# A change to a kernel

A Trainium2 kernel in Tile for eight cores. Each change is traced through the code before it is run; then its result is given, and at the end why.

## The inputs

From the reference program:

~~~python
kernel_name = 'mk_adaln_d1_jaxref_r8_b4ba29'
~~~

The reference program's inputs, by name, type and shape, before any split over the cores:

~~~text
L0_attn_u: bfloat16 [1, 2048, 128]
L0_attn_log_A: bfloat16 [128]
L0_attn_W_B: bfloat16 [128, 128]
L0_attn_b_B: bfloat16 [128]
L0_attn_W_C: bfloat16 [128, 128]
L0_attn_b_C: bfloat16 [128]
L0_attn_W_D: bfloat16 [128, 128]
L0_attn_b_D: bfloat16 [128]
L0_attn_log_dt: bfloat16 [1]
L0_ffn_router_w: bfloat16 [160, 128]
L0_ffn_expert_bias: bfloat16 [160]
L0_ffn_w_gate: bfloat16 [160, 64, 128]
L0_ffn_w_down: bfloat16 [160, 128, 64]
L0_ffn_w_gate_shared: bfloat16 [64, 128]
L0_ffn_w_down_shared: bfloat16 [128, 64]
L0_c: bfloat16 [1, 128]
L0_wmod: bfloat16 [128, 768]
~~~

## The kernel

This version passes the check below.

~~~python
import numpy as np
import concourse.bass as bass
from concourse import mybir
BF = mybir.dt.bfloat16
F32 = mybir.dt.float32
AF = mybir.ActivationFunctionType
ALU = mybir.AluOpType
RG = [list(range(8))]
EPS = 1e-5
SHARD = ("core_a", "core_b", "hbm")
def input_shard_spec():
    return {"L0_attn_u": (None, SHARD, None), "L0_ffn_w_gate": (None, SHARD, None)}
def bc(ap, n):
    return ap.unsqueeze(1).broadcast_to([ap.shape[0], n, ap.shape[1]])
def carry_table():
    t = np.zeros((8, 16), np.float32)
    for c in range(8):
        for j in range(8):
            t[c, j] = 256 * max(c - 1 - j, 0)
            t[c, 8 + j] = 1.0 if j < c else 0.0
    return np.ascontiguousarray(np.broadcast_to(t[:, None, :], (8, 128, 16))).reshape(8 * 128, 16)
def kernel(tc, ins, outs):
    nc = tc.nc
    table = nc.inline_tensor(carry_table(), name="carry_table")
    with (
        tc.sbuf_pool(name="w", bufs=1) as w,
        tc.sbuf_pool(name="hp", bufs=7) as hp,
        tc.psum_pool(name="ap", bufs=1) as accp,
        tc.manual_schedule(),
    ):
        body(tc, nc, ins, outs[0], table, w, hp, accp)
def body(tc, nc, ins, out, table, w, hp, accp):
    V, S, T, G, D = nc.vector, nc.scalar, nc.tensor, nc.gpsimd, nc.sync
    WG, WD = ins["L0_ffn_w_gate"], ins["L0_ffn_w_down"]
    al = w.tile([128, 8, 1], F32, name="al")
    wgT = [w.tile([128, 8, 2, 128], BF, name="wgT%d" % k) for k in range(4)]
    rem = w.tile([128, 8, 4, 128], BF, name="rem")
    S.preload_act_table_set("natural_log_exp_and_others")
    pid = S.partition_id()
    x = w.tile([128, 2, 128], BF, name="x")
    D.dma_start(out=x[:], in_=ins["L0_attn_u"][0].rearrange("(p j) d -> p j d", j=2))
    cols = w.tile([128, 5], BF, name="cols")
    D.dma_start(out=cols[:, 0:1], in_=ins["L0_c"][0:1, :].rearrange("a d -> d a"))
    wmod = w.tile([128, 768], BF, name="wmod")
    D.dma_start(out=wmod[:], in_=ins["L0_wmod"][:, :])
    wB = w.tile([128, 128], BF, name="wB")
    D.dma_start(out=wB[:], in_=ins["L0_attn_W_B"][:, :])
    wC = w.tile([128, 128], BF, name="wC")
    D.dma_start(out=wC[:], in_=ins["L0_attn_W_C"][:, :])
    wD = w.tile([128, 128], BF, name="wD")
    D.dma_start(out=wD[:], in_=ins["L0_attn_W_D"][:, :])
    wgl = w.tile([128, 10, 128], BF, name="wgl")
    D.dma_start(out=wgl[:, 0:8, :], in_=WG[0:128])
    wd = w.tile([128, 128, 64], BF, name="wd")
    cuts = [5 * q for q in range(8)] + [40 + 8 * q for q in range(12)]
    for a, b in zip(cuts, cuts[1:]):
        D.dma_start(out=wd[:, a:b, :], in_=WD[0:128, a:b, :])
    D.dma_start(out=wgl[:, 8:10, :], in_=WG[128:160].rearrange("e (g s) h -> (e g) s h", s=2))
    ctab = w.tile([128, 16], F32, name="ctab")
    S.dma_start(out=ctab[:], in_=table[bass.ds(pid * 128, 128), :])
    rows = w.tile([1, 320], BF, name="rows")
    identf = w.tile([128, 128], F32, name="identf")
    G.memset(identf[:], 0.0)
    G.affine_select(out=identf[:], in_=identf[:], compare_op=ALU.not_equal, fill=1.0, base=0,
                    pattern=[[-1, 128]], channel_multiplier=1)
    G.dma_start(out=cols[:, 2:3], in_=ins["L0_attn_log_A"][:].unsqueeze(1))
    G.dma_start(out=cols[:, 1:2], in_=ins["L0_attn_log_dt"][:].unsqueeze(0).broadcast_to([128, 1]))
    G.dma_start(out=rows[0:1, 0:128], in_=ins["L0_attn_b_B"][:].unsqueeze(0))
    G.dma_start(out=rows[0:1, 160:320], in_=ins["L0_ffn_expert_bias"][:].unsqueeze(0))
    G.dma_start(out=cols[:, 3:4], in_=ins["L0_attn_b_C"][:].unsqueeze(1))
    G.dma_start(out=cols[:, 4:5], in_=ins["L0_attn_b_D"][:].unsqueeze(1))
    iota = w.tile([128, 256], F32, name="iota")
    G.iota(iota[:], pattern=[[1, 256]], base=1, channel_multiplier=0, allow_small_or_imprecise_dtypes=True)
    rw = w.tile([80, 2, 128], BF, name="rw")
    G.dma_start(out=rw[:], in_=ins["L0_ffn_router_w"][:, :].rearrange("(p j) h -> p j h", j=2))
    wgs = w.tile([64, 128], BF, name="wgs")
    G.dma_start(out=wgs[:], in_=ins["L0_ffn_w_gate_shared"][:, :])
    wds = w.tile([128, 64], BF, name="wds")
    G.dma_start(out=wds[:], in_=ins["L0_ffn_w_down_shared"][:, :])
    onesb = w.tile([128, 256], BF, name="onesb")
    V.memset(onesb[:], 1.0)
    eps = w.tile([128, 1], F32, name="eps")
    V.memset(eps[:], EPS)
    onesf = w.tile([128, 128], F32, name="onesf")
    V.memset(onesf[:], 1.0)
    identb = w.tile([128, 128], BF, name="identb")
    V.tensor_copy(out=identb[:], in_=identf[:])
    y = [accp.tile([128, 128], F32, tag="AB"[j], name="y%d" % j) for j in range(2)]
    def stats(src, tag):
        st = w.tile([128, 2, 6], F32, name="st" + tag)
        mv = w.tile([128, 2, 2], F32, name="mv" + tag)
        for j in range(2):
            V.bn_stats(out=st[:, j, :], in_=src[j])
        for j in range(2):
            V.bn_aggr(out=mv[:, j, :], in_=st[:, j, :])
        rs = w.tile([128, 2], F32, name="rs" + tag)
        S.activation(rs[:], mv[:, :, 1], AF.Ln, bias=eps[:])
        S.activation(rs[:], rs[:], AF.Exp, scale=-0.5)
        return mv, rs
    def normalize(src, dst, mv, rs, tag):
        nm = w.tile([128, 1], F32, name="nm" + tag)
        V.scalar_tensor_tensor(out=nm[:], in0=mv[:, 1, 0:1], scalar=-1.0, in1=rs[:, 1:2], op0=ALU.mult, op1=ALU.mult)
        S.activation(dst[1][:], src[1], AF.Identity, bias=nm[:], scale=rs[:, 1:2])
        V.tensor_scalar(out=dst[0][:], in0=src[0], scalar1=mv[:, 0, 0:1], scalar2=rs[:, 0:1],
                        op0=ALU.subtract, op1=ALU.mult)
    early = tc.collective(replica_groups=RG, shared_outs=[al[:], rem[:]] + [t[:] for t in wgT], sems=6)
    cc = early.__enter__()
    with tc.psum_pool(name="pp", bufs=1) as pp:
        warm = pp.tile([128, 128], F32, tag="p5", name="warm")
        def keep_warm(n):
            for _ in range(n):
                T.matmul(warm[:], lhsT=onesb[:, 0:128], rhs=onesb[:, 0:128], start=True, stop=True)
        keep_warm(27)
        silf = w.tile([128, 1], F32, name="silf")
        S.activation(silf[:], cols[:, 0:1], AF.Exp, scale=-1.0)
        mv1, rs1 = stats([x[:, 0, :], x[:, 1, :]], "1")
        V.tensor_scalar(out=silf[:], in0=silf[:], scalar1=1.0, scalar2=None, op0=ALU.add)
        V.reciprocal(out=silf[:], in_=silf[:])
        sil = w.tile([128, 2], BF, name="sil")
        V.tensor_tensor(out=sil[:, 0:1], in0=silf[:], in1=cols[:, 0:1], op=ALU.mult)
        V.scalar_tensor_tensor(out=sil[:, 1:2], in0=silf[:], scalar=cols[:, 0:1], in1=sil[:, 0:1],
                               op0=ALU.mult, op1=ALU.subtract)
        xn = [w.tile([128, 128], F32, name="xn%d" % j) for j in range(2)]
        normalize([x[:, 0, :], x[:, 1, :]], xn, mv1, rs1, "1")
        modp = pp.tile([128, 6, 2], F32, tag="p0", name="modp")
        for k in range(6):
            T.matmul(modp[:, k, :], lhsT=wmod[:, k * 128:(k + 1) * 128], rhs=sil[:], start=True, stop=True)
        mod = w.tile([128, 6], F32, name="mod")
        V.tensor_reduce(out=mod[:], in_=modp[:], axis=mybir.AxisListType.X, op=ALU.add)
        sa, ca, ga, sb, cb, gb = (mod[:, k:k + 1] for k in range(6))
        V.tensor_scalar(out=mod[:, 1::3], in0=mod[:, 1::3], scalar1=1.0, scalar2=None, op0=ALU.add)
        wbt = pp.tile([128, 128], BF, tag="p1", name="wbt")
        T.transpose(wbt[:], wB[:], identb[:])
        wBT = w.tile([128, 128], BF, name="wBT")
        S.copy(out=wBT[:], in_=wbt[:])
        tx = []
        for j in range(2):
            tx.append(pp.tile([128, 128], F32, tag="p%d" % (2 + j), name="tx"))
            T.transpose(tx[j][:], xn[j][:], identf[:])
        dtA = w.tile([128, 2], F32, name="dtA")
        S.activation(dtA[:], cols[:, 1:3], AF.Exp)
        hT = w.tile([128, 256], BF, name="hT")
        V.tensor_scalar(out=hT[:, 0::2], in0=tx[0][:], scalar1=ca, scalar2=sa, op0=ALU.mult, op1=ALU.add)
        S.activation(hT[:, 1::2], tx[1][:], AF.Identity, bias=sa, scale=ca)
        nega = w.tile([128, 1], F32, name="nega")
        V.scalar_tensor_tensor(out=nega[:], in0=dtA[:, 0:1], scalar=-1.0, in1=dtA[:, 1:2], op0=ALU.mult, op1=ALU.mult)
        abar = w.tile([128, 1], F32, name="abar")
        S.activation(abar[:], nega[:], AF.Exp)
        keep_warm(2)
        bu = pp.tile([128, 256], F32, tag="p4", name="bu")
        T.matmul(bu[:], lhsT=rows[0:1, 0:128], rhs=onesb[0:1, :], start=True, stop=False)
        T.matmul(bu[:], lhsT=wBT[:], rhs=hT[:], start=False, stop=True)
        sg = w.tile([128, 2], F32, name="sg")
        gab = mod[:, 2::3]
        V.tensor_scalar(out=sg[:], in0=gab, scalar1=0.0, scalar2=2.0, op0=ALU.is_ge, op1=ALU.mult)
        V.scalar_tensor_tensor(out=gab, in0=gab, scalar=-1.0, in1=gab, op0=ALU.mult, op1=ALU.max)
        V.tensor_scalar(out=gab, in0=gab, scalar1=0.25, scalar2=None, op0=ALU.max)
        V.scalar_tensor_tensor(out=gab, in0=sg[:], scalar=-1.0, in1=gab, op0=ALU.add, op1=ALU.mult)
        bsum = w.tile([128, 1], F32, name="bsum")
        G.tensor_tensor(out=bsum[:], in0=cols[:, 3:4], in1=cols[:, 4:5], op=ALU.add)
        diag = w.tile([128, 128], F32, name="diag")
        G.tensor_scalar(out=diag[:], in0=identf[:], scalar1=bsum[:], scalar2=ga, op0=ALU.mult, op1=ALU.mult)
        xs = w.tile([128, 256], F32, name="xs")
        V.tensor_tensor_scan(out=xs[:], data0=abar[:].broadcast_to([128, 256]), data1=bu[:], initial=0.0,
                             op0=ALU.mult, op1=ALU.add)
        inc = cc.remote_dma_broadcast_einops(al[:], xs[:, 255:256], remote_sem=cc.sems[0], repeat="R p f -> S p R f")
        wT = w.tile([128, 8, 128], BF, name="wT")
        rT = w.tile([128, 4, 128], BF, name="rT")
        def flip(tag, k0):
            tp = pp.tile([128, 4, 128], BF, tag=tag, name="tp")
            for k in range(4):
                T.transpose(tp[:, k, :], wgl[:, k0 + k, :], identb[:])
            S.copy(out=wT[:, k0:k0 + 4, :], in_=tp[:])
        def send(k):
            return cc.remote_dma_broadcast_einops(
                wgT[k][:].rearrange("p r s e -> p r (s e)"), wT[:, 2 * k:2 * k + 2, :].rearrange("p s e -> p (s e)"),
                remote_sem=cc.sems[1 + k], repeat="R p f -> S p R f")
        wCs = w.tile([128, 128], F32, name="wCs")
        V.tensor_scalar(out=wCs[:], in0=wC[:], scalar1=ga, scalar2=dtA[:, 0:1], op0=ALU.mult, op1=ALU.mult)
        wDs = w.tile([128, 128], BF, name="wDs")
        V.tensor_scalar(out=wDs[:], in0=wD[:], scalar1=ga, scalar2=None, op0=ALU.mult)
        apow = w.tile([128, 256], F32, name="apow")
        coef = w.tile([128, 8], F32, name="coef")
        S.activation(apow[:], iota[:], AF.Exp, scale=nega[:])
        S.activation(coef[:], ctab[:, 0:8], AF.Exp, scale=nega[:])
        V.tensor_tensor(out=coef[:], in0=coef[:], in1=ctab[:, 8:16], op=ALU.mult)
        for j in range(2):
            T.matmul(y[j][:], lhsT=identb[:], rhs=x[:, j, :], start=True, stop=False)
        flip("p0", 0)
        flip("p4", 4)
        incs = [send(0), send(1)]
        tcf = pp.tile([128, 128], F32, tag="p2", name="tcf")
        T.transpose(tcf[:], wCs[:], identf[:])
        tdb = pp.tile([128, 128], BF, tag="p3", name="tdb")
        T.transpose(tdb[:], wDs[:], identb[:])
        wCT = w.tile([128, 128], F32, name="wCT")
        V.tensor_copy(out=wCT[:], in_=tcf[:])
        wDT = w.tile([128, 128], BF, name="wDT")
        V.tensor_copy(out=wDT[:], in_=tdb[:])
        for j in range(2):
            T.matmul(y[j][:], lhsT=onesf[:], rhs=diag[:], start=False, stop=False)
        for j in range(2):
            T.matmul(y[j][:], lhsT=xs[:, j::2], rhs=wCT[:], start=False, stop=False)
            T.matmul(y[j][:], lhsT=hT[:, j::2], rhs=wDT[:], start=False, stop=False)
        gbi = w.tile([128, 1], F32, name="gbi")
        V.reciprocal(out=gbi[:], in_=gb)
        dgs = w.tile([128, 2, 128], F32, name="dgs")
        G.tensor_scalar(out=dgs[:, 0, :], in0=identf[:], scalar1=gb, scalar2=None, op0=ALU.mult)
        G.tensor_scalar(out=dgs[:, 1, :], in0=identf[:], scalar1=gbi[:], scalar2=None, op0=ALU.mult)
        cc.wait_inc(cc.sems[0], inc, acquire=[al[:]])
        carry = w.tile([128, 1], F32, name="carry")
        cj = w.tile([128, 8], F32, name="cj")
        V.scalar_tensor_tensor(out=cj[:], in0=al[:, :, 0], scalar=1.0, in1=coef[:], op0=ALU.mult, op1=ALU.mult,
                               accum_out=carry[:])
        wcc = w.tile([128, 128], F32, name="wcc")
        V.tensor_scalar(out=wcc[:], in0=wCT[:], scalar1=carry[:], scalar2=None, op0=ALU.mult)
        for j in range(2):
            T.matmul(y[j][:], lhsT=apow[:, j::2], rhs=wcc[:], start=False, stop=True)
        ts = pp.tile([128, 512], BF, tag="p1", name="ts")
        for j in range(2):
            T.transpose(ts[:, 192 + 80 * j:272 + 80 * j], rw[:, j, :], identb[0:80, 0:80])
        T.transpose(ts[:, 0:64], wgs[:], identb[0:64, 0:64])
        T.transpose(ts[0:64, 64:192], wds[:], identb[:])
        wgsT = w.tile([128, 64], BF, name="wgsT")
        S.copy(out=wgsT[:], in_=ts[:, 0:64])
        wdsT = w.tile([64, 128], BF, name="wdsT")
        S.copy(out=wdsT[:], in_=ts[0:64, 64:192])
        mv2, rs2 = stats([y[0][:], y[1][:]], "2")
        gbp = pp.tile([128, 2, 128], F32, tag="p0", name="gbp")
        T.matmul(gbp[:].rearrange("p a b -> p (a b)"), lhsT=onesf[:], rhs=dgs[:].rearrange("p a b -> p (a b)"),
                 start=True, stop=True)
        keep_warm(8)
        rwT = w.tile([128, 160], F32, name="rwT")
        V.tensor_copy(out=rwT[:].rearrange("h (p j) -> h j p", j=2), in_=ts[:, 192:352].rearrange("h (j p) -> h j p", j=2))
        xn2 = [w.tile([128, 128], F32, name="xn2%d" % j) for j in range(2)]
        normalize([y[0][:], y[1][:]], xn2, mv2, rs2, "2")
        S.preload_act_table_set("sigmoid_and_others")
        h2f = w.tile([128, 256], F32, name="h2f")
        tx2 = []
        for j in range(2):
            tx2.append(pp.tile([128, 128], F32, tag="p%d" % (2 + j), name="tx2"))
            T.transpose(tx2[j][:], xn2[j][:], identf[:])
        for j in range(2):
            V.tensor_scalar(out=h2f[:, j * 128:(j + 1) * 128], in0=tx2[j][:], scalar1=cb, scalar2=sb,
                            op0=ALU.mult, op1=ALU.add)
        h2 = w.tile([128, 256], BF, name="h2")
        V.tensor_copy(out=h2[:], in_=h2f[:])
        lg = pp.tile([128, 2, 160], F32, tag="p5", name="lg")
        T.matmul(lg[:], lhsT=onesb[0:1, 0:128], rhs=bc(rows[0:1, 160:320], 2), start=True, stop=False)
        for j in range(2):
            T.matmul(lg[:, j, :], lhsT=h2f[:, j * 128:(j + 1) * 128], rhs=rwT[:], start=False, stop=(j == 1))
        pr = w.tile([128, 2, 160], F32, name="pr")
        S.activation(pr[:], lg[:], AF.Sigmoid)
        S.preload_act_table_set("silu_and_others")
        gbr = w.tile([128, 2, 128], F32, name="gbr")
        x1g = w.tile([128, 2, 128], F32, name="x1g")
        V.tensor_copy(out=gbr[:], in_=gbp[:])
        for j in range(2):
            V.tensor_tensor(out=x1g[:, j, :], in0=y[j][:], in1=gbr[:, 1, :], op=ALU.mult)
        for k in range(2):
            cc.wait_inc(cc.sems[1 + k], incs[k], acquire=[wgT[k][:]])
    with tc.psum_pool(name="zp", bufs=3, reuse_waits="tile") as zp:
        xa = w.tile([128, 8, 2, 128], BF, name="xa")
        groups = []
        for k in range(3):
            for q in range(4):
                tiles = [(wgT[k][:, r, s, :], wd[:, :, 8 * r + 2 * k + s]) for r in (2 * q, 2 * q + 1) for s in range(2)]
                groups.append((tiles, 0, 2, 0))
        for j in range(2):
            for q in range(2):
                tiles = [(wgT[3][:, r, s, :], wd[:, :, 8 * r + 6 + s]) for r in range(4 * q, 4 * q + 4) for s in range(2)]
                groups.append((tiles, j, j + 1, 0))
            for q in range(2):
                tiles = [(rem[:, r, s, :], rem[:, r, 2 + s, :]) for r in range(4 * q, 4 * q + 4) for s in range(2)]
                groups.append((tiles, j, j + 1, 1))
        n = len(groups)
        h1s, hws = {}, {}
        facc = {}
        cT = w.tile([128, 2, 256], BF, name="cT")
        def up(g):
            tiles, a, b, m = groups[g]
            z = zp.tile([128, 1024], F32, tag="z", name="z")
            wdt = 128 * (b - a)
            for k, (lhsT, _) in enumerate(tiles):
                T.matmul(z[:, k * wdt:(k + 1) * wdt], lhsT=lhsT, rhs=h2[:, a * 128:b * 128], start=True, stop=True)
            h1s[g] = hp.tile([128, 1024], BF, name="h1")
            S.activation(h1s[g][:], z[:], AF.Silu)
        def gate(g):
            tiles, a, b, m = groups[g]
            hws[g] = hp.tile([128, 1024], BF, name="hw")
            shape = "p (k t) -> p k t"
            V.tensor_tensor(out=hws[g][:].rearrange(shape, k=len(tiles)), in0=h1s[g][:].rearrange(shape, k=len(tiles)),
                            in1=bc(cT[:, m, a * 128:b * 128], len(tiles)), op=ALU.mult)
        def down(g):
            tiles, a, b, m = groups[g]
            for k, (_, rhs) in enumerate(tiles):
                for j in range(a, b):
                    c0 = (k * (b - a) + j - a) * 128
                    last = k == len(tiles) - 1 and g == (15 if j == 0 else 19)
                    T.matmul(facc[j][:], lhsT=hws[g][:, c0:c0 + 128], rhs=rhs, start=False, stop=last)
        zs = zp.tile([64, 256], F32, tag="z", name="zs")
        T.matmul(zs[:], lhsT=wgsT[:], rhs=h2[:], start=True, stop=True)
        hs = w.tile([64, 256], BF, name="hs")
        S.activation(hs[:], zs[:], AF.Silu)
        facc[0] = accp.tile([128, 128], F32, tag="A", name="facc0")
        T.matmul(facc[0][:], lhsT=identf[:], rhs=x1g[:, 0, :], start=True, stop=False)
        up(0)
        wdrl = w.tile([128, 32, 8], BF, name="wdrl")
        S.dma_start(out=wdrl[:], in_=WD[128:160, :, bass.ds(pid * 8, 8)].rearrange("e h i -> h e i"))
        up(1)
        up(2)
        T.matmul(facc[0][:], lhsT=hs[:, 0:128], rhs=wdsT[:], start=False, stop=False)
        mx = w.tile([128, 2, 8], F32, name="mx")
        zap = w.tile([128, 2, 160], F32, name="zap")
        for j in range(2):
            V.max(out=mx[:, j, :], in_=pr[:, j, :])
        for j in range(2):
            V.match_replace(out=zap[:, j, :], in_to_replace=mx[:, j, :], in_values=pr[:, j, :], imm_value=0.0)
        ssum = w.tile([128, 2], F32, name="ssum")
        V.tensor_reduce(out=ssum[:], in_=mx[:], axis=mybir.AxisListType.X, op=ALU.add)
        V.tensor_scalar(out=ssum[:], in0=ssum[:], scalar1=1e-9, scalar2=0.4, op0=ALU.add, op1=ALU.mult)
        tw = w.tile([128, 2, 160], F32, name="tw")
        V.tensor_tensor(out=tw[:, :, 0:128], in0=pr[:, :, 0:128], in1=zap[:, :, 0:128], op=ALU.subtract)
        G.tensor_tensor(out=tw[:, :, 128:160], in0=pr[:, :, 128:160], in1=zap[:, :, 128:160], op=ALU.subtract)
        V.reciprocal(out=ssum[:], in_=ssum[:])
        cx = w.tile([128, 2, 128], BF, name="cx")
        cxr = w.tile([128, 2, 32, 4], BF, name="cxr")
        ctp = accp.tile([128, 2, 128], BF, tag="B", name="ctp")
        for j in range(2):
            V.tensor_scalar(out=cx[:, j, :], in0=tw[:, j, 0:128], scalar1=ssum[:, j:j + 1], scalar2=None, op0=ALU.mult)
            T.transpose(ctp[:, j, :], cx[:, j, :], identb[:])
        V.tensor_copy(out=cT[:, 0, :], in_=ctp[:].rearrange("e j p -> e (j p)"))
        for j in range(2):
            G.tensor_scalar(out=cxr[:, j], in0=tw[:, j, 128:160].unsqueeze(2).broadcast_to([128, 32, 4]),
                            scalar1=ssum[:, j:j + 1], scalar2=None, op0=ALU.mult)
        incs += [send(2), send(3)]
        wdrp = w.tile([128, 2, 32, 4], BF, name="wdrp")
        G.tensor_copy(out=wdrp[:], in_=wdrl[:].rearrange("h e (g s) -> h s e g", s=2))
        facc[1] = accp.tile([128, 128], F32, tag="B", name="facc1")
        up(3)
        T.matmul(facc[1][:], lhsT=identf[:], rhs=x1g[:, 1, :], start=True, stop=False)
        T.matmul(facc[1][:], lhsT=hs[:, 128:256], rhs=wdsT[:], start=False, stop=False)
        ob = [w.tile([128, 128], BF, name="ob%d" % j) for j in range(2)]
        def finish(j):
            V.tensor_tensor(out=ob[j][:], in0=facc[j][:], in1=gbr[:, 0, :], op=ALU.mult)
            return cx2.remote_dma_broadcast_einops(xa[:, :, j, :], ob[j][:], remote_sem=cx2.sems[j], repeat="R p f -> S p R f")
        for g in range(n):
            if g == 4:
                tp2 = zp.tile([128, 4, 128], BF, tag="z", name="tp2")
                for k in range(2):
                    T.transpose(tp2[:, k, :], wgl[:, 8 + k, :], identb[:])
                for k in range(2):
                    T.transpose(tp2[:, 2 + k, :], wdrp[:, k, :, :].rearrange("h e g -> h (e g)"), identb[:])
                V.tensor_copy(out=rT[:], in_=tp2[:])
                incr = cc.remote_dma_broadcast_einops(
                    rem[:].rearrange("p r s e -> p r (s e)"), rT[:].rearrange("p s e -> p (s e)"), remote_sem=cc.sems[5],
                    repeat="R p f -> S p R f")
                for k in (2, 3):
                    cc.wait_inc(cc.sems[1 + k], incs[k], acquire=[wgT[k][:]])
                cc.wait_inc(cc.sems[5], incr, acquire=[rem[:]])
                early.__exit__(None, None, None)
            if g + 4 < n:
                up(g + 4)
            gate(g)
            if g == 8:
                ctr = zp.tile([128, 2, 128], BF, tag="z", name="ctr")
                for j in range(2):
                    T.transpose(ctr[:, j, :], cxr[:, j].rearrange("t e g -> t (e g)"), identb[:])
                V.tensor_copy(out=cT[:, 1, :], in_=ctr[:].rearrange("e j p -> e (j p)"))
            down(g)
            if g == 16:
                late = tc.collective(replica_groups=RG, shared_outs=[xa[:]], sems=2)
                cx2 = late.__enter__()
            if g == 17:
                inc2 = [finish(0)]
        inc2.append(finish(1))
        for j in range(2):
            cx2.wait_inc(cx2.sems[j], inc2[j], acquire=[xa[:, :, j, :]])
        late.__exit__(None, None, None)
        D.dma_start(out=out[0].rearrange("(r p j) d -> p r (j d)", r=8, p=128), in_=xa[:].rearrange("p r j d -> p r (j d)"))
~~~

## The check

Each version is built for the chip and then run in the instruction-level simulator with its race detector on. The run must end, and the outputs must be finite and agree with the reference within bounds. A version can fail by a data race, a semaphore race, a deadlock, NaN or inf, wrong values, a read of memory that it has not written, or a refusal by the build. The simulator fills memory that was never written with NaN and refuses most reads of bytes that still belong to an earlier tile. Tile gives a tile its slot at its first write; tiles of one tag take their slots in the order in which the code first writes them, while other ready work may be reordered; a deadlock over slots is found when the kernel is built.

## Change 1, to the kernel above

~~~diff
--- before.py
+++ after.py
@@ -52,10 +52,10 @@
     wgl = w.tile([128, 10, 128], BF, name="wgl")
     D.dma_start(out=wgl[:, 0:8, :], in_=WG[0:128])
     wd = w.tile([128, 128, 64], BF, name="wd")
-    cuts = [5 * q for q in range(8)] + [40 + 8 * q for q in range(12)]
-    for a, b in zip(cuts, cuts[1:]):
-        D.dma_start(out=wd[:, a:b, :], in_=WD[0:128, a:b, :])
-    D.dma_start(out=wgl[:, 8:10, :], in_=WG[128:160].rearrange("e (g s) h -> (e g) s h", s=2))
+    def load_wd(a, b):
+        for q in range(a, b):
+            D.dma_start(out=wd[:, 8 * q:8 * q + 8, :], in_=WD[0:128, 8 * q:8 * q + 8, :])
+    load_wd(0, 5)
     ctab = w.tile([128, 16], F32, name="ctab")
     S.dma_start(out=ctab[:], in_=table[bass.ds(pid * 128, 128), :])
     rows = w.tile([1, 320], BF, name="rows")
@@ -69,8 +69,9 @@
     G.dma_start(out=rows[0:1, 160:320], in_=ins["L0_ffn_expert_bias"][:].unsqueeze(0))
     G.dma_start(out=cols[:, 3:4], in_=ins["L0_attn_b_C"][:].unsqueeze(1))
     G.dma_start(out=cols[:, 4:5], in_=ins["L0_attn_b_D"][:].unsqueeze(1))
-    iota = w.tile([128, 256], F32, name="iota")
-    G.iota(iota[:], pattern=[[1, 256]], base=1, channel_multiplier=0, allow_small_or_imprecise_dtypes=True)
+    ramp = w.tile([128, 2, 256], F32, name="ramp")
+    G.iota(ramp[:, 1, :], pattern=[[-1, 256]], base=255, channel_multiplier=0, allow_small_or_imprecise_dtypes=True)
+    G.iota(ramp[:, 0, :], pattern=[[1, 256]], base=1, channel_multiplier=0, allow_small_or_imprecise_dtypes=True)
     rw = w.tile([80, 2, 128], BF, name="rw")
     G.dma_start(out=rw[:], in_=ins["L0_ffn_router_w"][:, :].rearrange("(p j) h -> p j h", j=2))
     wgs = w.tile([64, 128], BF, name="wgs")
@@ -140,10 +141,12 @@
         dtA = w.tile([128, 2], F32, name="dtA")
         S.activation(dtA[:], cols[:, 1:3], AF.Exp)
         hT = w.tile([128, 256], BF, name="hT")
+        nega = w.tile([128, 1], F32, name="nega")
+        V.scalar_tensor_tensor(out=nega[:], in0=dtA[:, 0:1], scalar=-1.0, in1=dtA[:, 1:2], op0=ALU.mult, op1=ALU.mult)
         V.tensor_scalar(out=hT[:, 0::2], in0=tx[0][:], scalar1=ca, scalar2=sa, op0=ALU.mult, op1=ALU.add)
         S.activation(hT[:, 1::2], tx[1][:], AF.Identity, bias=sa, scale=ca)
-        nega = w.tile([128, 1], F32, name="nega")
-        V.scalar_tensor_tensor(out=nega[:], in0=dtA[:, 0:1], scalar=-1.0, in1=dtA[:, 1:2], op0=ALU.mult, op1=ALU.mult)
+        apow = w.tile([128, 2, 256], F32, name="apow")
+        S.activation(apow[:, 1, :], ramp[:, 1, :], AF.Exp, scale=nega[:])
         abar = w.tile([128, 1], F32, name="abar")
         S.activation(abar[:], nega[:], AF.Exp)
         keep_warm(2)
@@ -161,9 +164,15 @@
         diag = w.tile([128, 128], F32, name="diag")
         G.tensor_scalar(out=diag[:], in0=identf[:], scalar1=bsum[:], scalar2=ga, op0=ALU.mult, op1=ALU.mult)
         xs = w.tile([128, 256], F32, name="xs")
+        last = w.tile([128, 1], F32, name="last")
+        V.scalar_tensor_tensor(out=xs[:], in0=bu[:], scalar=1.0, in1=apow[:, 1, :], op0=ALU.mult, op1=ALU.mult,
+                               accum_out=last[:])
+        inc = cc.remote_dma_broadcast_einops(al[:], last[:], remote_sem=cc.sems[0], repeat="R p f -> S p R f")
         V.tensor_tensor_scan(out=xs[:], data0=abar[:].broadcast_to([128, 256]), data1=bu[:], initial=0.0,
                              op0=ALU.mult, op1=ALU.add)
-        inc = cc.remote_dma_broadcast_einops(al[:], xs[:, 255:256], remote_sem=cc.sems[0], repeat="R p f -> S p R f")
+        gbv = w.tile([128, 2], F32, name="gbv")
+        V.reciprocal(out=gbv[:, 1:2], in_=gb)
+        V.tensor_copy(out=gbv[:, 0:1], in_=gb)
         wT = w.tile([128, 8, 128], BF, name="wT")
         rT = w.tile([128, 4, 128], BF, name="rT")
         def flip(tag, k0):
@@ -175,20 +184,17 @@
             return cc.remote_dma_broadcast_einops(
                 wgT[k][:].rearrange("p r s e -> p r (s e)"), wT[:, 2 * k:2 * k + 2, :].rearrange("p s e -> p (s e)"),
                 remote_sem=cc.sems[1 + k], repeat="R p f -> S p R f")
+        gd = w.tile([128, 1], F32, name="gd")
+        G.tensor_tensor(out=gd[:], in0=ga, in1=dtA[:, 0:1], op=ALU.mult)
         wCs = w.tile([128, 128], F32, name="wCs")
-        V.tensor_scalar(out=wCs[:], in0=wC[:], scalar1=ga, scalar2=dtA[:, 0:1], op0=ALU.mult, op1=ALU.mult)
+        S.activation(wCs[:], wC[:], AF.Copy, scale=gd[:])
         wDs = w.tile([128, 128], BF, name="wDs")
-        V.tensor_scalar(out=wDs[:], in0=wD[:], scalar1=ga, scalar2=None, op0=ALU.mult)
-        apow = w.tile([128, 256], F32, name="apow")
+        S.activation(wDs[:], wD[:], AF.Copy, scale=ga)
+        S.activation(apow[:, 0, :], ramp[:, 0, :], AF.Exp, scale=nega[:])
         coef = w.tile([128, 8], F32, name="coef")
-        S.activation(apow[:], iota[:], AF.Exp, scale=nega[:])
         S.activation(coef[:], ctab[:, 0:8], AF.Exp, scale=nega[:])
-        V.tensor_tensor(out=coef[:], in0=coef[:], in1=ctab[:, 8:16], op=ALU.mult)
         for j in range(2):
             T.matmul(y[j][:], lhsT=identb[:], rhs=x[:, j, :], start=True, stop=False)
-        flip("p0", 0)
-        flip("p4", 4)
-        incs = [send(0), send(1)]
         tcf = pp.tile([128, 128], F32, tag="p2", name="tcf")
         T.transpose(tcf[:], wCs[:], identf[:])
         tdb = pp.tile([128, 128], BF, tag="p3", name="tdb")
@@ -197,16 +203,21 @@
         V.tensor_copy(out=wCT[:], in_=tcf[:])
         wDT = w.tile([128, 128], BF, name="wDT")
         V.tensor_copy(out=wDT[:], in_=tdb[:])
+        V.tensor_tensor(out=coef[:], in0=coef[:], in1=ctab[:, 8:16], op=ALU.mult)
+        flip("p0", 0)
         for j in range(2):
             T.matmul(y[j][:], lhsT=onesf[:], rhs=diag[:], start=False, stop=False)
         for j in range(2):
             T.matmul(y[j][:], lhsT=xs[:, j::2], rhs=wCT[:], start=False, stop=False)
             T.matmul(y[j][:], lhsT=hT[:, j::2], rhs=wDT[:], start=False, stop=False)
-        gbi = w.tile([128, 1], F32, name="gbi")
-        V.reciprocal(out=gbi[:], in_=gb)
-        dgs = w.tile([128, 2, 128], F32, name="dgs")
-        G.tensor_scalar(out=dgs[:, 0, :], in0=identf[:], scalar1=gb, scalar2=None, op0=ALU.mult)
-        G.tensor_scalar(out=dgs[:, 1, :], in0=identf[:], scalar1=gbi[:], scalar2=None, op0=ALU.mult)
+        incs = [send(0)]
+        gbd = nc.dram_tensor("gbd", [2, 128], F32)
+        gbr = w.tile([128, 2, 128], F32, name="gbr")
+        G.dma_start(out=gbd[:, :].rearrange("a p -> p a"), in_=gbv[:])
+        G.dma_start(out=gbr[:], in_=gbd[:, :].unsqueeze(0).broadcast_to([128, 2, 128]))
+        G.memset(wd[0:1, 40:41, 0:1], 0.0)
+        load_wd(5, 16)
+        D.dma_start(out=wgl[:, 8:10, :], in_=WG[128:160].rearrange("e (g s) h -> (e g) s h", s=2))
         cc.wait_inc(cc.sems[0], inc, acquire=[al[:]])
         carry = w.tile([128, 1], F32, name="carry")
         cj = w.tile([128, 8], F32, name="cj")
@@ -215,67 +226,71 @@
         wcc = w.tile([128, 128], F32, name="wcc")
         V.tensor_scalar(out=wcc[:], in0=wCT[:], scalar1=carry[:], scalar2=None, op0=ALU.mult)
         for j in range(2):
-            T.matmul(y[j][:], lhsT=apow[:, j::2], rhs=wcc[:], start=False, stop=True)
+            T.matmul(y[j][:], lhsT=apow[:, 0, j::2], rhs=wcc[:], start=False, stop=True)
+        flip("p4", 4)
         ts = pp.tile([128, 512], BF, tag="p1", name="ts")
         for j in range(2):
             T.transpose(ts[:, 192 + 80 * j:272 + 80 * j], rw[:, j, :], identb[0:80, 0:80])
         T.transpose(ts[:, 0:64], wgs[:], identb[0:64, 0:64])
         T.transpose(ts[0:64, 64:192], wds[:], identb[:])
+        mv2, rs2 = stats([y[0][:], y[1][:]], "2")
+        keep_warm(14)
+        rwT = w.tile([128, 160], F32, name="rwT")
+        V.tensor_copy(out=rwT[:].rearrange("h (p j) -> h j p", j=2), in_=ts[:, 192:352].rearrange("h (j p) -> h j p", j=2))
+        xn2 = [w.tile([128, 128], F32, name="xn2%d" % j) for j in range(2)]
+        normalize([y[0][:], y[1][:]], xn2, mv2, rs2, "2")
         wgsT = w.tile([128, 64], BF, name="wgsT")
         S.copy(out=wgsT[:], in_=ts[:, 0:64])
         wdsT = w.tile([64, 128], BF, name="wdsT")
         S.copy(out=wdsT[:], in_=ts[0:64, 64:192])
-        mv2, rs2 = stats([y[0][:], y[1][:]], "2")
-        gbp = pp.tile([128, 2, 128], F32, tag="p0", name="gbp")
-        T.matmul(gbp[:].rearrange("p a b -> p (a b)"), lhsT=onesf[:], rhs=dgs[:].rearrange("p a b -> p (a b)"),
-                 start=True, stop=True)
-        keep_warm(8)
-        rwT = w.tile([128, 160], F32, name="rwT")
-        V.tensor_copy(out=rwT[:].rearrange("h (p j) -> h j p", j=2), in_=ts[:, 192:352].rearrange("h (j p) -> h j p", j=2))
-        xn2 = [w.tile([128, 128], F32, name="xn2%d" % j) for j in range(2)]
-        normalize([y[0][:], y[1][:]], xn2, mv2, rs2, "2")
         S.preload_act_table_set("sigmoid_and_others")
         h2f = w.tile([128, 256], F32, name="h2f")
+        h2 = w.tile([128, 256], BF, name="h2")
+        lg = pp.tile([128, 2, 160], F32, tag="p4", name="lg")
+        pr = w.tile([128, 2, 160], F32, name="pr")
+        x1 = w.tile([128, 2, 128], F32, name="x1")
+        T.matmul(lg[:], lhsT=onesb[0:1, 0:128], rhs=bc(rows[0:1, 160:320], 2), start=True, stop=False)
         tx2 = []
         for j in range(2):
-            tx2.append(pp.tile([128, 128], F32, tag="p%d" % (2 + j), name="tx2"))
+            tx2.append(pp.tile([128, 128], F32, tag="p%d" % (2 * j), name="tx2"))
             T.transpose(tx2[j][:], xn2[j][:], identf[:])
         for j in range(2):
             V.tensor_scalar(out=h2f[:, j * 128:(j + 1) * 128], in0=tx2[j][:], scalar1=cb, scalar2=sb,
                             op0=ALU.mult, op1=ALU.add)
-        h2 = w.tile([128, 256], BF, name="h2")
+        for j in range(2):
+            T.matmul(lg[:, j, :], lhsT=h2f[:, j * 128:(j + 1) * 128], rhs=rwT[:], start=False, stop=(j == 1))
         V.tensor_copy(out=h2[:], in_=h2f[:])
-        lg = pp.tile([128, 2, 160], F32, tag="p5", name="lg")
-        T.matmul(lg[:], lhsT=onesb[0:1, 0:128], rhs=bc(rows[0:1, 160:320], 2), start=True, stop=False)
-        for j in range(2):
-            T.matmul(lg[:, j, :], lhsT=h2f[:, j * 128:(j + 1) * 128], rhs=rwT[:], start=False, stop=(j == 1))
-        pr = w.tile([128, 2, 160], F32, name="pr")
         S.activation(pr[:], lg[:], AF.Sigmoid)
         S.preload_act_table_set("silu_and_others")
-        gbr = w.tile([128, 2, 128], F32, name="gbr")
+        wdrl = w.tile([128, 32, 8], BF, name="wdrl")
+        S.dma_start(out=wdrl[:], in_=WD[128:160, :, bass.ds(pid * 8, 8)].rearrange("e h i -> h e i"))
+        for j in range(2):
+            V.tensor_copy(out=x1[:, j, :], in_=y[j][:])
         x1g = w.tile([128, 2, 128], F32, name="x1g")
-        V.tensor_copy(out=gbr[:], in_=gbp[:])
-        for j in range(2):
-            V.tensor_tensor(out=x1g[:, j, :], in0=y[j][:], in1=gbr[:, 1, :], op=ALU.mult)
-        for k in range(2):
-            cc.wait_inc(cc.sems[1 + k], incs[k], acquire=[wgT[k][:]])
+        xhi = w.tile([128, 2, 128], BF, name="xhi")
+        xlo = w.tile([128, 2, 128], BF, name="xlo")
+        G.tensor_tensor(out=x1g[:], in0=x1[:], in1=bc(gbr[:, 1, :], 2), op=ALU.mult)
+        incs += [send(1)]
+        cc.wait_inc(cc.sems[1], incs[0], acquire=[wgT[0][:]])
     with tc.psum_pool(name="zp", bufs=3, reuse_waits="tile") as zp:
         xa = w.tile([128, 8, 2, 128], BF, name="xa")
         groups = []
-        for k in range(3):
-            for q in range(4):
-                tiles = [(wgT[k][:, r, s, :], wd[:, :, 8 * r + 2 * k + s]) for r in (2 * q, 2 * q + 1) for s in range(2)]
-                groups.append((tiles, 0, 2, 0))
-        for j in range(2):
-            for q in range(2):
-                tiles = [(wgT[3][:, r, s, :], wd[:, :, 8 * r + 6 + s]) for r in range(4 * q, 4 * q + 4) for s in range(2)]
-                groups.append((tiles, j, j + 1, 0))
-            for q in range(2):
-                tiles = [(rem[:, r, s, :], rem[:, r, 2 + s, :]) for r in range(4 * q, 4 * q + 4) for s in range(2)]
-                groups.append((tiles, j, j + 1, 1))
+        def add(tiles, a, b, m):
+            size = 8 // (b - a)
+            groups.extend((tiles[q:q + size], a, b, m) for q in range(0, len(tiles), size))
+        def main(k):
+            return [(wgT[k][:, r, s, :], wd[:, :, 8 * r + 2 * k + s]) for r in range(8) for s in range(2)]
+        rest = [(rem[:, r, s, :], rem[:, r, 2 + s, :]) for r in range(8) for s in range(2)]
+        for k in range(2):
+            for j in range(2):
+                add(main(k), j, j + 1, 0)
+        add(main(2), 0, 2, 0)
+        for j in range(2):
+            add(main(3), j, j + 1, 0)
+            add(rest, j, j + 1, 1)
         n = len(groups)
         h1s, hws = {}, {}
-        facc = {}
+        facc, begun = {}, set()
         cT = w.tile([128, 2, 256], BF, name="cT")
         def up(g):
             tiles, a, b, m = groups[g]
@@ -284,67 +299,81 @@
             for k, (lhsT, _) in enumerate(tiles):
                 T.matmul(z[:, k * wdt:(k + 1) * wdt], lhsT=lhsT, rhs=h2[:, a * 128:b * 128], start=True, stop=True)
             h1s[g] = hp.tile([128, 1024], BF, name="h1")
-            S.activation(h1s[g][:], z[:], AF.Silu)
+            for c in halves(g):
+                S.activation(h1s[g][:, c], z[:, c], AF.Silu)
+        def halves(g):
+            return [slice(0, 512), slice(512, 1024)] if g == 0 else [slice(0, 1024)]
         def gate(g):
             tiles, a, b, m = groups[g]
             hws[g] = hp.tile([128, 1024], BF, name="hw")
-            shape = "p (k t) -> p k t"
-            V.tensor_tensor(out=hws[g][:].rearrange(shape, k=len(tiles)), in0=h1s[g][:].rearrange(shape, k=len(tiles)),
-                            in1=bc(cT[:, m, a * 128:b * 128], len(tiles)), op=ALU.mult)
+            for c in halves(g):
+                k = len(tiles) // len(halves(g))
+                V.tensor_tensor(out=hws[g][:, c].rearrange("p (k t) -> p k t", k=k),
+                                in0=h1s[g][:, c].rearrange("p (k t) -> p k t", k=k),
+                                in1=bc(cT[:, m, a * 128:b * 128], k), op=ALU.mult)
+        def add_to(j, lhsT, rhs, stop=False):
+            T.matmul(facc[j][:], lhsT=lhsT, rhs=rhs, start=j not in begun, stop=stop)
+            begun.add(j)
         def down(g):
             tiles, a, b, m = groups[g]
             for k, (_, rhs) in enumerate(tiles):
                 for j in range(a, b):
                     c0 = (k * (b - a) + j - a) * 128
                     last = k == len(tiles) - 1 and g == (15 if j == 0 else 19)
-                    T.matmul(facc[j][:], lhsT=hws[g][:, c0:c0 + 128], rhs=rhs, start=False, stop=last)
-        zs = zp.tile([64, 256], F32, tag="z", name="zs")
-        T.matmul(zs[:], lhsT=wgsT[:], rhs=h2[:], start=True, stop=True)
-        hs = w.tile([64, 256], BF, name="hs")
-        S.activation(hs[:], zs[:], AF.Silu)
-        facc[0] = accp.tile([128, 128], F32, tag="A", name="facc0")
-        T.matmul(facc[0][:], lhsT=identf[:], rhs=x1g[:, 0, :], start=True, stop=False)
-        up(0)
-        wdrl = w.tile([128, 32, 8], BF, name="wdrl")
-        S.dma_start(out=wdrl[:], in_=WD[128:160, :, bass.ds(pid * 8, 8)].rearrange("e h i -> h e i"))
-        up(1)
-        up(2)
-        T.matmul(facc[0][:], lhsT=hs[:, 0:128], rhs=wdsT[:], start=False, stop=False)
+                    add_to(j, hws[g][:, c0:c0 + 128], rhs, last)
+        for g in range(3):
+            up(g)
         mx = w.tile([128, 2, 8], F32, name="mx")
         zap = w.tile([128, 2, 160], F32, name="zap")
+        tw = w.tile([128, 2, 160], F32, name="tw")
+        ssum = w.tile([128, 2], F32, name="ssum")
+        cx = w.tile([128, 2, 128], BF, name="cx")
+        ctp = accp.tile([128, 2, 128], BF, tag="A", name="ctp")
         for j in range(2):
             V.max(out=mx[:, j, :], in_=pr[:, j, :])
-        for j in range(2):
+            V.tensor_reduce(out=ssum[:, j:j + 1], in_=mx[:, j, :], axis=mybir.AxisListType.X, op=ALU.add)
             V.match_replace(out=zap[:, j, :], in_to_replace=mx[:, j, :], in_values=pr[:, j, :], imm_value=0.0)
-        ssum = w.tile([128, 2], F32, name="ssum")
-        V.tensor_reduce(out=ssum[:], in_=mx[:], axis=mybir.AxisListType.X, op=ALU.add)
-        V.tensor_scalar(out=ssum[:], in0=ssum[:], scalar1=1e-9, scalar2=0.4, op0=ALU.add, op1=ALU.mult)
-        tw = w.tile([128, 2, 160], F32, name="tw")
-        V.tensor_tensor(out=tw[:, :, 0:128], in0=pr[:, :, 0:128], in1=zap[:, :, 0:128], op=ALU.subtract)
-        G.tensor_tensor(out=tw[:, :, 128:160], in0=pr[:, :, 128:160], in1=zap[:, :, 128:160], op=ALU.subtract)
-        V.reciprocal(out=ssum[:], in_=ssum[:])
-        cx = w.tile([128, 2, 128], BF, name="cx")
-        cxr = w.tile([128, 2, 32, 4], BF, name="cxr")
-        ctp = accp.tile([128, 2, 128], BF, tag="B", name="ctp")
-        for j in range(2):
+            V.tensor_scalar(out=ssum[:, j:j + 1], in0=ssum[:, j:j + 1], scalar1=1e-9, scalar2=0.4, op0=ALU.add, op1=ALU.mult)
+            V.tensor_tensor(out=tw[:, j, 0:128], in0=pr[:, j, 0:128], in1=zap[:, j, 0:128], op=ALU.subtract)
+            V.reciprocal(out=ssum[:, j:j + 1], in_=ssum[:, j:j + 1])
             V.tensor_scalar(out=cx[:, j, :], in0=tw[:, j, 0:128], scalar1=ssum[:, j:j + 1], scalar2=None, op0=ALU.mult)
             T.transpose(ctp[:, j, :], cx[:, j, :], identb[:])
-        V.tensor_copy(out=cT[:, 0, :], in_=ctp[:].rearrange("e j p -> e (j p)"))
+            V.tensor_copy(out=cT[:, 0, j * 128:(j + 1) * 128], in_=ctp[:, j, :])
+            if j == 0:
+                up(3)
+                gate(0)
+        cxr = w.tile([128, 2, 32, 4], BF, name="cxr")
+        G.tensor_tensor(out=tw[:, :, 128:160], in0=pr[:, :, 128:160], in1=zap[:, :, 128:160], op=ALU.subtract)
         for j in range(2):
             G.tensor_scalar(out=cxr[:, j], in0=tw[:, j, 128:160].unsqueeze(2).broadcast_to([128, 32, 4]),
                             scalar1=ssum[:, j:j + 1], scalar2=None, op0=ALU.mult)
         incs += [send(2), send(3)]
         wdrp = w.tile([128, 2, 32, 4], BF, name="wdrp")
         G.tensor_copy(out=wdrp[:], in_=wdrl[:].rearrange("h e (g s) -> h s e g", s=2))
-        facc[1] = accp.tile([128, 128], F32, tag="B", name="facc1")
-        up(3)
-        T.matmul(facc[1][:], lhsT=identf[:], rhs=x1g[:, 1, :], start=True, stop=False)
-        T.matmul(facc[1][:], lhsT=hs[:, 128:256], rhs=wdsT[:], start=False, stop=False)
+        G.tensor_copy(out=xhi[:], in_=x1g[:])
+        G.tensor_tensor(out=xlo[:], in0=x1g[:], in1=xhi[:], op=ALU.subtract)
+        facc[0] = accp.tile([128, 128], F32, tag="B", name="facc0")
+        facc[1] = accp.tile([128, 128], F32, tag="A", name="facc1")
+        cc.wait_inc(cc.sems[2], incs[1], acquire=[wgT[1][:]])
+        hs = w.tile([64, 256], BF, name="hs")
         ob = [w.tile([128, 128], BF, name="ob%d" % j) for j in range(2)]
         def finish(j):
             V.tensor_tensor(out=ob[j][:], in0=facc[j][:], in1=gbr[:, 0, :], op=ALU.mult)
             return cx2.remote_dma_broadcast_einops(xa[:, :, j, :], ob[j][:], remote_sem=cx2.sems[j], repeat="R p f -> S p R f")
         for g in range(n):
+            if g == 5:
+                for k in (2, 3):
+                    cc.wait_inc(cc.sems[1 + k], incs[k], acquire=[wgT[k][:]])
+                cc.wait_inc(cc.sems[5], incr, acquire=[rem[:]])
+                early.__exit__(None, None, None)
+            if g + 4 < n:
+                up(g + 4)
+            if g:
+                gate(g)
+            if g == 2:
+                zs = zp.tile([64, 256], F32, tag="z", name="zs")
+                T.matmul(zs[:], lhsT=wgsT[:], rhs=h2[:], start=True, stop=True)
+                S.activation(hs[:], zs[:], AF.Silu)
             if g == 4:
                 tp2 = zp.tile([128, 4, 128], BF, tag="z", name="tp2")
                 for k in range(2):
@@ -355,19 +384,17 @@
                 incr = cc.remote_dma_broadcast_einops(
                     rem[:].rearrange("p r s e -> p r (s e)"), rT[:].rearrange("p s e -> p (s e)"), remote_sem=cc.sems[5],
                     repeat="R p f -> S p R f")
-                for k in (2, 3):
-                    cc.wait_inc(cc.sems[1 + k], incs[k], acquire=[wgT[k][:]])
-                cc.wait_inc(cc.sems[5], incr, acquire=[rem[:]])
-                early.__exit__(None, None, None)
-            if g + 4 < n:
-                up(g + 4)
-            gate(g)
-            if g == 8:
+            if g == 7:
                 ctr = zp.tile([128, 2, 128], BF, tag="z", name="ctr")
                 for j in range(2):
                     T.transpose(ctr[:, j, :], cxr[:, j].rearrange("t e g -> t (e g)"), identb[:])
                 V.tensor_copy(out=cT[:, 1, :], in_=ctr[:].rearrange("e j p -> e (j p)"))
             down(g)
+            if g == 6:
+                for j in range(2):
+                    add_to(j, hs[:, j * 128:(j + 1) * 128], wdsT[:])
+                    add_to(j, identb[:], xhi[:, j, :])
+                    add_to(j, identb[:], xlo[:, j, :])
             if g == 16:
                 late = tc.collective(replica_groups=RG, shared_outs=[xa[:]], sems=2)
                 cx2 = late.__enter__()
~~~

### Trace

1. Hunks in order.
- `wd` loads: twenty cuts become `load_wd(0, 5)` early and `load_wd(5, 16)` later. The `wgl[:, 8:10]` load moves behind them.
- `iota` becomes `ramp` [128,2,256], with a descending second row.
- `nega` moves up, and `apow` becomes [128,2,256].
- `last` is produced by a weighted sum and broadcast in place of `xs[:, 255:256]`. `gbv` is new.
- `wCs`/`wDs` move to the scalar engine with `gd`. `coef` moves, and the flips and sends are spread out.
- `dgs`/`gbp` give way to the DRAM tensor `gbd` and `gbr`.
- `lg` goes to tag p4 and `tx2` to p0/p2. `x1`, `xhi` and `xlo` are new. Only `sems[1]` is waited for before the `zp` pool.
- Groups are rebuilt by `add`. `up` and `gate` use halves for g = 0. `add_to` sets `start`.
- `ctp` moves to tag A, `facc0` to B, `facc1` to A.
- The waits for sems 3, 4 and 5 move from `g == 4` to `g == 5`. `ctr` moves to 7, and the residual goes in at 6.

2. `wd` coverage. `load_wd(0, 5)` writes h rows 0..39. `load_wd(5, 16)` writes q = 5..15, rows 40..127. The union is 128 rows. `G.memset(wd[0:1, 40:41, 0:1], 0.0)` overlaps only q = 5, whose DMA comes later in code, so the loaded bytes are final under a write-after-write dependency. Nothing is missing.

3. Is `last` equal to the old scan end? The scan gives s[255] = sum over t of abar^(255-t)·bu[t]. Row 1 of `ramp` is 255-t, and `apow[:, 1, :]` is exp(nega·(255-t)). The product summed into `last` is the same value. `xs` is then overwritten in full by `tensor_tensor_scan`, before the `y` matmuls read it. `nega` is written before its first use, and `bu` is the only PSUM tensor input, which the VectorE rule in the Trainium skill (PSUM page) permits.

4. `wCs` and `wDs`. `gd` = ga·dt on GpSimd, all in SBUF. The activation takes a [128,1] pointer scale, and wC·(ga·dt) is the former product up to rounding. `ga` is read after the `gab` adjustments. `apow[:, 0, :]` is written before `apow[:, 0, j::2]` is read.

5. `gbd`. `gbv` holds gb in column 0 and 1/gb in column 1. The first GpSimd DMA writes [2,128], and the second reads it broadcast over partitions. Is the read ordered behind the write? The Trainium skill (DMA page) says two DMAs on one queue are not ordered and need the completion semaphore. No semaphore is written by hand; the dependency must come from Tile's access tracking of `gbd`, and the printed lines do not show that a plain `nc.dram_tensor` is tracked. This stays a doubt and is not counted as a fault. `gbr` is read as `gbr[:, 1, :]` for x1g and `gbr[:, 0, :]` in `finish`, the same rows as before.

6. PSUM tags in `pp`. p0: modp, tp of flip 0, tx2[0]. p4: bu, tp of flip 4, lg. p2: tcf, tx2[1]. p5: warm alone. Each earlier tile has its last reader ahead in code: `S.copy` for the flips, the scan for bu, `V.tensor_copy` for tcf. The bias matmul starts `lg` over both halves, and the two following matmuls accumulate. No cycle is visible.

7. Tags A and B. `ctp` is first written after `x1` has copied y[0], with `stats` and `normalize` earlier. `facc[0]` on B follows y[1], also copied. `facc[1]` on A follows `ctp`, read by the two `cT` copies before the loop. The first write of `facc[1]` is at g = 2. The order agrees with the code.

8. Groups by hand. `main(k)` has 16 tiles. For k = 0, size is 8//1 = 8, so each j gives two groups: g = 0,1 for j = 0 and g = 2,3 for j = 1. For k = 1: g = 4..7. `add(main(2), 0, 2, 0)` has size 4: g = 8..11. For j = 0: main(3) is 12,13 and rest is 14,15. For j = 1: 16,17 and 18,19. n = 20, so the constants 15 and 19 still mark the ends. `begun` receives 0 at g = 0 and 1 at g = 2, so the residual additions at g = 6 accumulate in both.

9. `cT` halves. `gate(0)` reads columns 0:128 after the j = 0 copy. Groups 2 and 3 read 128:256, written before the loop. Map 1 is first read at g = 14, and `ctr` fills it at g = 7.

10. When is each `wgT[k]` acquired, against the first `up` that reads it? `up(0..3)` read `wgT[0]`, after `cc.wait_inc(cc.sems[1], incs[0], ...)`. `up(4)` at g = 0 reads `wgT[1]`, after `cc.wait_inc(cc.sems[2], incs[1], ...)` ahead of the loop. Groups 4..7 run their `up` at g = 0..3.

At g = 4 the `if g == 5` test fails, then `up(g + 4)` is `up(8)`. By step 8, group 8 holds `wgT[2][:, r, s, :]` for r = 0,1. The wait on `cc.sems[3]` with `acquire=[wgT[2][:]]` sits under `if g == 5`, so it is issued after `up(8)`.

11. Could another line order it? `wgT[2]` has one kind of writer, the `send(2)` broadcasts of all eight cores, signalled only on `sems[3]`. Slices r = 0,1 come from cores 0 and 1, so a core such as 5 reads remote data entirely. `sems[1]` and `sems[2]` belong to sends 0 and 1, so they say nothing about send 2. The tensor queue starts group 8 after its earlier matmuls and a free `z` slot, both local events. Nothing closes the question: four stationary loads of `up(8)` and the incoming writes are unordered.

12. `rem` and `wgT[3]`. `up(12)` runs at g = 8, after the wait at g = 5, and `incr` is assigned at g = 4. Both are covered; `early.__exit__` follows the waits.

13. Slots in `zp`, three buffers: z tiles, `zs` after `up(6)`, `tp2` after `up(8)`, `ctr` after `up(11)`. Each has a reader that does not depend on a later slot. `hp` has seven buffers, with lookahead four. No deadlock appears.

14. Weighing. The certain fault is `up(8)` reading `wgT[2]` one trip ahead of its acquire. `send(2)` is issued before the loop, so several groups of work separate it from the read; the bytes may well have landed, yet no semaphore says so. The expected report is a data race between the remote write and the tensor engine's read. If the data were late, the first report could instead be a read of unwritten bytes. The `gbd` round trip is a lesser doubt of the same kind. The forecast is a failure by data race.

Verdict before the run: it fails with a data race (chance of passing: 6 in 100).

### Result

The version failed with a data race.

~~~text
concourse.bass_interp.WorkerRaceCondition: Worker process crashed during simulation: 1 (exit code 1), 2 (exit code 1), 3 (exit code 1), 4 (exit code 1), 5 (exit code 1), 6 (exit code 1), 7 (exit code 1), 8 (exit code 1)
Worker 1 raised bass_rust.RaceCondition: Multi-core race on wgT2_108: prior op issued by core 0, current op issued by core 0 (detected on core 0)
READ(wgT2_108) without proper synchronization with prior op WRITE(wgT2_108) that updates collective_3_88 to 2, but this READ only waited on collective_3_88 >= 0.
Prior Instruction I-489 :  PL RemoteDMABroadcastHostgenTriggerAnt out=[dt.bfloat16@wgT2_108_set:[[2048, 128], [1, 2048]]] in=[dt.bfloat16@wT_274_set+512:[[1024, 128], [1, 256]]] contiguous_bytes=512 remote_sem=104 remote_sem_name=collective_3_88 local_sem_update=SyncUpdate(sync_type='semaphore', id=129, ant_name='DMAHOSTGEN0_88', update_mode='sem-add-imm', update_value=16, update_reg=None) src_stride_d=0 src_stride_i=262144 src_stride_j=0 dst_stride_s=512 dst_stride_i=262144 dst_stride_j=0 dim_i=128 dim_j=1 dst_shared=False cce=0 cce_dtype=0 replica_group_size=8 port_peer_only=False  layer=tim [cut]
Current Instruction I-1234 :  PE Ldweights wait:S[DMAHOSTGEN0_88]>=32 in=[dt.bfloat16@wgT2_108_set:[[2048, 128], [1, 128]]] tile_size=(128, 128) tile_position=(0, 0)  layer=timed_kernel
Prior Instruction Traceback:
File "kernel.py", line 31, in kernel
body(tc, nc, ins, outs[0], table, w, hp, accp)
File "kernel.py", line 350, in body
incs += [send(2), send(3)]
File "kernel.py", line 184, in send
return cc.remote_dma_broadcast_einops(
~~~

## Trying a fix

Step 10 found this fault. The prior write is `send(2)`, adding 2 to `collective_3_88` (`cc.sems[3]`); the current read of `wgT2_108` is an Ldweights that required only >= 0. Its printed `DMAHOSTGEN0_88` >= 32 is a local count. `acquire=[wgT[2][:]]` must precede `up(8)`.

~~~diff
--- before.py
+++ after.py
@@ -362,7 +362,8 @@
             return cx2.remote_dma_broadcast_einops(xa[:, :, j, :], ob[j][:], remote_sem=cx2.sems[j], repeat="R p f -> S p R f")
         for g in range(n):
+            if g == 4:
+                cc.wait_inc(cc.sems[3], incs[2], acquire=[wgT[2][:]])
             if g == 5:
-                for k in (2, 3):
-                    cc.wait_inc(cc.sems[1 + k], incs[k], acquire=[wgT[k][:]])
+                cc.wait_inc(cc.sems[4], incs[3], acquire=[wgT[3][:]])
                 cc.wait_inc(cc.sems[5], incr, acquire=[rem[:]])
                 early.__exit__(None, None, None)
~~~

With `wgT[2]` declared at g = 4, `up(8)` waits for the full count. `wgT[3]` and `rem` are first read by `up(12)` and `up(14)`, after g = 5. Every send 2 is issued before the loop, so the earlier dependency closes no cycle between cores. No tile or slot is added. The main remaining risk is the `gbd` round trip through DRAM, whose tracking the printed lines do not prove; a smaller one is another hidden fault. Chance of passing: 85 in 100.

The patched version passed the check.

The run confirms that declaring the `sems[3]` wait at g = 4 orders the loads of `up(8)` behind the pushes, and shows no second fault in the simulator; the patched version was not run on a chip. The patch cures the fault. `wgT[3]`, `rem` and the exit keep their place at g = 5, so only the move of the `sems[3]` wait is taken back. Declaring it just before the loop would serve as well.

## Why change 1 failed

By default `cc.wait_inc` executes nothing; this core's later accesses of its `acquire=` buffers wait for the count. Before the change the wait stood under `if g == 4:`, ahead of `up(g + 4)`, and so bound `up(8)`.

The load's local wait is likely this core's own send completion. It says nothing of peers, whose pushes fill the other slices: r = 1 comes from core 1. So a late peer would give a chip stale weights (not run); harm is possible.

The trace in hindsight. The forecast was right. Steps 10 and 11 decided it.

Step 6 is false in "p2: tcf, tx2[1]": `tx` also takes "p%d" % (2 + j), so p2 holds tx[0], tcf and tx2[1]. `hT[:, 0::2]` reads tx[0] ahead of tcf, so the conclusion stands. Step 1 is false as written in "Only `sems[1]` is waited for before the `zp` pool": the wait on `cc.sems[0]` for `al` also stands before it. Among the `wgT` waits the sentence holds, and the verdict does not turn on it.

Step 14's alternative, an unwritten read if data were late, was a guess; worker 1's printed report is the data race.

Step 5's doubt about `gbd` rested on unseen tracking. The patched version keeps those lines unchanged and passes, which settles it for the simulator only.

To carry over. When a wait for a collective is moved inside a loop that reads ahead, compute the trip that issues the first read of each acquired buffer, here g = 8 - 4, and check that the acquire is declared before it in the code.
